# A change to a kernel

A Trainium2 kernel in raw Bass. Each change is traced through the code before it is run; then its result is given, and at the end why.

## The inputs

The reference program's inputs, by name, type and shape:

~~~text
x: float32 [2, 512, 128]
ctx_512: float32 [2, 77, 64]
L0_attn_Wqkv_w: float32 [128, 128]
L0_attn_Wqkv_b: float32 [128]
L0_attn_U: float32 [8, 32]
L0_attn_Wo_w: float32 [128, 128]
L0_xattn_Wq: float32 [128, 128]
L0_xattn_Wkv: float32 [256, 64]
L0_xattn_Wo: float32 [128, 128]
L0_ffn_w1: float32 [8, 352, 128]
L0_ffn_w2: float32 [8, 128, 352]
L0_ffn_w3: float32 [8, 352, 128]
L0_ffn_new_w1: float32 [1, 352, 128]
L0_ffn_new_w2: float32 [1, 128, 352]
L0_ffn_new_w3: float32 [1, 352, 128]
L0_ffn_gate_weight: float32 [8, 128]
L0_ffn_new_gate_weight: float32 [1, 128]
L0_ffn_gate_bias: float32 [1]
L1_attn_W_dt: float32 [128, 128]
L1_attn_b_dt: float32 [128]
L1_attn_W_B: float32 [16, 128]
L1_attn_W_C: float32 [16, 128]
L1_attn_D_param: float32 [128]
L1_attn_A_log: float32 [128, 16]
L1_attn_gamma: float32 [128]
L1_attn_beta: float32 [128]
L1_xattn_Wq: float32 [128, 128]
L1_xattn_bq: float32 [128]
L1_xattn_Wk: float32 [64, 128]
L1_xattn_bk: float32 [128]
L1_xattn_Wv: float32 [64, 128]
L1_xattn_bv: float32 [128]
L1_xattn_Wo: float32 [128, 128]
L1_xattn_bo: float32 [128]
L1_ffn_g1: float32 [128]
L1_ffn_g2: float32 [128]
L1_ffn_wq: float32 [128, 1024]
L1_ffn_wk: float32 [128, 256]
L1_ffn_wv: float32 [128, 256]
L1_ffn_wo: float32 [1024, 128]
L1_ffn_router_w: float32 [128, 8]
L1_ffn_router_b: float32 [8]
L1_ffn_w1: float32 [8, 128, 256]
L1_ffn_w2: float32 [8, 128, 256]
L1_ffn_w3: float32 [8, 256, 128]
L2_attn_WQ: float32 [128, 128]
L2_attn_bQ: float32 [128]
L2_attn_WK: float32 [128, 128]
L2_attn_bK: float32 [128]
L2_attn_WV: float32 [128, 128]
L2_attn_bV: float32 [128]
L2_attn_WO: float32 [128, 128]
L2_attn_bO: float32 [128]
L2_attn_WQr: float32 [8, 16]
L2_attn_WKr: float32 [8, 16]
L2_xattn_Wq: float32 [128, 1024]
L2_xattn_Wk: float32 [64, 1024]
L2_xattn_Wv: float32 [64, 1024]
L2_xattn_Wo: float32 [1024, 128]
L2_xattn_bo: float32 [128]
L2_ffn_router_weight: float32 [32, 128]
L2_ffn_router_bias: float32 [32]
L2_ffn_gate_w: float32 [32, 64, 128]
L2_ffn_up_w: float32 [32, 64, 128]
L2_ffn_down_w: float32 [32, 128, 64]
L2_ffn_shared_gate_w: float32 [128, 128]
L2_ffn_shared_up_w: float32 [128, 128]
L2_ffn_shared_down_w: float32 [128, 128]
L3_attn_proj: float32 [16, 8, 32]
L3_attn_w_qkv: float32 [384, 128]
L3_attn_w_out: float32 [128, 128]
L3_attn_b_out: float32 [128]
L3_attn_gamma: float32 [128]
L3_attn_beta: float32 [128]
L3_attn_w1: float32 [512, 128]
L3_attn_b1: float32 [512]
L3_attn_w2: float32 [128, 512]
L3_attn_b2: float32 [128]
L3_xattn_ln1_g: float32 [128]
L3_xattn_ln1_b: float32 [128]
L3_xattn_ln2_g: float32 [128]
L3_xattn_ln2_b: float32 [128]
L3_xattn_a1_wq: float32 [16, 128, 32]
L3_xattn_a1_wk: float32 [16, 128, 32]
L3_xattn_a1_wv: float32 [16, 128, 32]
L3_xattn_a1_li1_w: float32 [512, 128]
L3_xattn_a1_li1_b: float32 [128]
L3_xattn_a1_lnx_g: float32 [128]
L3_xattn_a1_lnx_b: float32 [128]
L3_xattn_a1_lny_g: float32 [128]
L3_xattn_a1_lny_b: float32 [128]
L3_xattn_a1_ln3_g: float32 [128]
L3_xattn_a1_ln3_b: float32 [128]
L3_xattn_a1_li2_w: float32 [128, 512]
L3_xattn_a1_li2_b: float32 [512]
L3_xattn_a1_li3_w: float32 [512, 128]
L3_xattn_a1_li3_b: float32 [128]
L3_xattn_a2_wq: float32 [16, 128, 32]
L3_xattn_a2_wk: float32 [16, 64, 32]
L3_xattn_a2_wv: float32 [16, 64, 32]
L3_xattn_a2_li1_w: float32 [512, 128]
L3_xattn_a2_li1_b: float32 [128]
L3_xattn_a2_lnx_g: float32 [128]
L3_xattn_a2_lnx_b: float32 [128]
L3_xattn_a2_lny_g: float32 [64]
L3_xattn_a2_lny_b: float32 [64]
L3_xattn_a2_ln3_g: float32 [128]
L3_xattn_a2_ln3_b: float32 [128]
L3_xattn_a2_li2_w: float32 [128, 512]
L3_xattn_a2_li2_b: float32 [512]
L3_xattn_a2_li3_w: float32 [512, 128]
L3_xattn_a2_li3_b: float32 [128]
L3_ffn_W_r: float32 [128, 128]
L3_ffn_W_k: float32 [128, 128]
L3_ffn_W_v: float32 [128, 128]
L3_ffn_mu_r: float32 [128]
L3_ffn_mu_k: float32 [128]
~~~

## The kernel

This version passes the check below. Parts that the changes do not touch are left out, as marked.

~~~python
import itertools
from collections import namedtuple
from contextlib import ExitStack
import numpy as np
import concourse.bass as bass
from concourse import mybir
from concourse.alu_op_type import AluOpType as ALU
ACT = mybir.ActivationFunctionType
F32 = mybir.dt.float32
BF16 = mybir.dt.bfloat16
U32 = mybir.dt.uint32
AX_X = mybir.AxisListType.X
P = 128
B, S = 2, 512
TOK = B * S
NT = TOK // P
ST = S // P
# ... lines 18 to 21 left out
ROUND = 1.5 * 2.0 ** 23
class Signal:
    def __init__(self, sem):
        self.sem, self.base, self.sent = sem, 0, 0
    def up(self, n=1):
        self.sent += n
        return self.sem
    def at(self, n):
        return self.base + n
def width(pack):
    return sum(cols for _, _, cols in MATRICES[pack])
# ... lines 33 to 41 left out
    def big2(self, a, n):
        return self.big[1][:, a:a + n]
# ... lines 44 to 51 left out
        at = 0
# ... lines 53 to 58 left out
        memory, at = self.memories[pack]
# ... lines 60 to 76 left out
    s.base = s.sent
    return s
def seq(eng, step, ins):
    ins.then_inc(step.up(), 1)
    eng.wait_ge(step.sem, step.sent)
# ... lines 82 to 128 left out
    dve_step = counter(c, "dve_step")
# ... lines 130 to 163 left out
def act_copy(c, dst, bias=None, scale=1.0, func=None):
# ... lines 165 to 167 left out
        return c.nc.scalar.activation(dst, bank, func or ACT.Identity, bias=0.0 if bias is None else bias, scale=scale)
    return emit
def dve_copy(c, dst, bias=None, row=None):
# ... lines 171 to 177 left out
def halves(c, products, rows, dst, bias=None, first="act"):
    other = "dve" if first == "act" else "act"
    out = []
    for half, who in ((0, first), (1, other)):
# ... lines 182 to 185 left out
Norm = namedtuple("Norm", "out eps rms second rows plain turned plain_turned", defaults=(1e-5, False, None, None, None, (), None))
Front = namedtuple("Front", "src dst bf make", defaults=(False, None))
def product_of(c, srcT, w, n=1):
    return lambda t: [(srcT[:, i, t * P:(t + 1) * P], w[:, i * P:(i + 1) * P]) for i in range(n)]
def turned_back(c, srcT):
    return product_of(c, srcT.unsqueeze(1), c.ident[:])
def copy_scaled(c, eng, dst, src, g, b):
    if g is None:
        return eng.tensor_copy(dst, src)
    if b is None:
        return eng.tensor_scalar(dst, src, g, None, ALU.mult)
    return eng.tensor_scalar(dst, src, g, b, ALU.mult, ALU.add)
class Norms:
    SUM, FRONT, TURNED = (2, 3), (4, 5), (0, 1, 6, 7)
    def __init__(self, c, product, steps, base=None, row=None, total=None, front=None, weigh=None, store=None, sums=None,
                 turned=None, fronts=None, by_halves=False):
        self.c, self.product, self.steps, self.front, self.weigh, self.store = c, product, steps, front, weigh, store
# ... lines 203 to 209 stand in the diff
        self.front_ready, self.front_act, self.front_dve, self.sum_ready, self.stats_ready, self.rstd_ready, self.shift_ready = (
            counter(c, name(x)) for x in ("front_ready", "front_act", "front_dve", "sum_ready", "stats_ready", "rstd_ready", "shift_ready"))
        self.norm_ready, self.turned_ready, self.plain_act, self.plain_dve, self.plain_turned = (counter(c, name(x)) for x in (
            "norm_ready", "turned_ready", "plain_act", "plain_dve", "plain_turned"))
        self.step = counter(c, name("norm_step"))
    def place(self, i, half):
        return half * len(self.steps) + i if self.by_halves else 2 * i + half
    def source(self, i, t):
# ... lines 218 to 241 stand in the diff
            heads_done(pe, 0)
        if self.front:
            self.turn_front(pe, 0)
            yield
            pe.wait_ge(self.front_dve.sem, self.front_dve.at(1))
        yield from self.add_up(pe, 0)
    def leave(self):
        self.FRONT, self.TURNED = (4, 6), (0, None, 6, None)
        if not self.front:
            self.SUM = (2, 5)
        return self
# ... lines 253 to 255 left out
    def product_second(self, pe):
        if self.front:
            pe.wait_ge(self.front_act.sem, self.front_act.at(1))
        yield from self.add_up(pe, 1)
    def leave_second(self, summed=False):
# ... lines 261 to 268 stand in the diff
        self.own_sum(dve, 0)
        for i, s in enumerate(self.steps):
            self.own_stats(dve, i, 0)
            if s is self.final and (self.front or self.by_halves):
# ... lines 273 to 279 stand in the diff
        for i in range(len(self.steps)):
            if i:
                self.own_stats(dve, i, 1)
# ... lines 283 to 289 stand in the diff
        if heads_done:
            heads_done(pe, 1)
        self.front_second(pe)
        for _ in self.product_second(pe):
            pass
        for pair in range(NT // 2 if final.turned else 0):
            self.turn_pair(pe, pair)
        for half in range(2 if final.plain_turned is not None else 0):
            done = self.plain_dve if half else self.plain_act
            pe.wait_ge(done.sem, done.at(1))
# ... lines 300 to 302 left out
    def turn_pair(self, pe, pair):
        c = self.c
        pe.wait_ge(self.norm_ready.sem, self.norm_ready.at(pair + 1))
        for k in range(2):
            last = c.nc.tensor.transpose(c.bank[self.TURNED[pair]][:, k * P:(k + 1) * P], self.final.out[:, 2 * pair + k, :], c.ident[:])
        last.then_inc(self.turned_ready.up(), 1)
    def move_pair(self, queue, eng, pair):
        c = self.c
        queue.wait_ge(self.turned_ready.sem, self.turned_ready.at(pair + 1))
        for dst, g, b in self.final.turned:
            d, src = dst[:, 2 * pair * P:2 * (pair + 1) * P], c.bank[self.TURNED[pair]][:, 0:2 * P]
            if eng is c.nc.vector:
                copy_scaled(c, eng, d, src, g, b)
            elif g is None:
# ... lines 317 to 331 stand in the diff
                last = scalar.copy(d, src)
            else:
                last = scalar.activation(d, src, ACT.Identity, bias=0.0 if b is None else b, scale=g)
        last.then_inc(self.moved.up(), 1)
# ... lines 336 to 356 left out
    def turn_plain(self, pe, half):
        c, done = self.c, self.plain_dve if half else self.plain_act
        pe.wait_ge(done.sem, done.at(1))
# ... lines 360 to 362 left out
    def move_plain(self, queue, copy, half):
        queue.wait_ge(self.plain_turned.sem, self.plain_turned.at(half + 1))
        copy(self.final.plain_turned[:, half * S:(half + 1) * S], self.c.bank[self.FRONT[half]][:, :])
    def scale(self, i, t):
# ... lines 367 to 381 stand in the diff
        for t in self.tiles(half):
            last = vector.bn_stats(c.stats[:, t, :], self.source(i, t))
        seq(dve, step, last)
        for t in self.tiles(half):
            last = vector.bn_aggr(mv[:, t, :], c.stats[:, t, :])
        seq(dve, step, last)
        var = mv[:, ts, 1]
        if s.rms:
            seq(dve, step, vector.tensor_tensor(mv[:, ts, 0], mv[:, ts, 0], mv[:, ts, 0], ALU.mult))
            seq(dve, step, vector.tensor_tensor(var, var, mv[:, ts, 0], ALU.add))
        if s.second is None:
            vector.tensor_scalar(var, var, s.eps, None, ALU.add).then_inc(self.stats_ready.up(), 1)
        else:
            vector.tensor_scalar(c.spread[:, half, 0, :], var, s.eps, None, ALU.add)
            vector.tensor_scalar(c.spread[:, half, 1, :], var, 1.0 + s.second, s.eps * s.second, ALU.mult, ALU.add).then_inc(
                self.stats_ready.up(), 1)
        if s.rows:
            for t in self.tiles(half):
                last = vector.scalar_tensor_tensor(out=s.out[:, t, :], in0=self.source(i, t), scalar=mv[:, t, 0:1], in1=s.rows[0],
                                                   op0=ALU.subtract, op1=ALU.mult)
            seq(dve, step, last)
    def own_norm(self, dve, i, half):
        c, s, step = self.c, self.steps[i], self.step
        vector, mv = c.nc.vector, c.mv
        dve.wait_ge(self.rstd_ready.sem, self.rstd_ready.at(self.place(i, half) + 1))
        if s.plain is not None and (half == 0 or s is not self.final):
            vector.scalar_tensor_tensor(out=c.shift[:, half, :], in0=mv[:, half * ST:(half + 1) * ST, 0], scalar=-1.0,
                                        in1=c.both[:, half, 0, :], op0=ALU.mult, op1=ALU.mult).then_inc(self.shift_ready.up(), 1)
        for t in self.tiles(half):
            if s.rows:
                b = s.rows[1] if len(s.rows[1].shape) == 2 else s.rows[1][:, t, :]
                last = vector.scalar_tensor_tensor(out=s.out[:, t, :], in0=s.out[:, t, :], scalar=self.scale(i, t), in1=b,
                                                   op0=ALU.mult, op1=ALU.add)
            elif s.rms:
                last = vector.tensor_scalar(s.out[:, t, :], self.source(i, t), self.scale(i, t), None, ALU.mult)
            else:
                last = vector.tensor_scalar(s.out[:, t, :], self.source(i, t), mv[:, t, 0:1], self.scale(i, t), ALU.subtract, ALU.mult)
            if s is self.final and t % 2:
# ... lines 420 to 429 stand in the diff
                    heads_done(dve, 0)
                self.front.make(dve, self.step, 0).then_inc(self.front_made.up(), 1)
            dve.wait_ge(self.front_ready.sem, self.front_ready.at(1))
            vector.tensor_copy(self.front.dst[:, 0:S], self.front_bank(0)[:, 0:S]).then_inc(self.front_dve.up(), 1)
    def dve_rest(self, dve, heads_done=None):
        c, final, n = self.c, self.final, len(self.steps)
        vector = c.nc.vector
        if self.front and self.front.make:
            if heads_done:
                heads_done(dve, 1)
            self.front.make(dve, self.step, 1).then_inc(self.front_made.up(), 1)
        for half in range(2):
# ... lines 442 to 458 left out
    def powers(self, pool):
        for i in range(len(self.steps)):
            for half in range(2):
                self.power(pool, i, half)
    def powers_of(self, pool, half):
        for i in range(len(self.steps)):
            self.power(pool, i, half)
    def power(self, pool, i, half):
        c, ts = self.c, slice(half * ST, (half + 1) * ST)
        pool.wait_ge(self.stats_ready.sem, self.stats_ready.at(self.place(i, half) + 1))
        if self.steps[i].second is None:
            power = c.nc.gpsimd.tensor_tensor(c.rstd[:, ts], c.mv[:, ts, 1], c.minus_half[:, 0:ST], ALU.pow)
        else:
            power = c.nc.gpsimd.tensor_tensor(c.both[:, half], c.spread[:, half], c.minus_half[:, 0:2 * ST].rearrange("p (z t) -> p z t", z=2),
                                              ALU.pow)
        power.then_inc(self.rstd_ready.up(), 1)
    def act_rest(self, act):
        c, final = self.c, self.final
# ... lines 477 to 487 left out
        for pair in range(3 if final.turned else 0):
# ... lines 489 to 518 left out
def row_attention(c, key_tiles, dk, queries, keys, vop, scale, Y, mask=None, projections=(), needs=None, finish=None, defer=False,
                  prior=None, early=0, late=0, ones=None, loads=(), dense=0, pace=1):
# ... lines 521 to 527 stand in the diff
    W = P // HB
    turned = dk == 8
    M = dk + 1 if turned else dk
    nkt, klen, pairs, NEP = len(key_tiles), sum(key_tiles), HB // 2, 4
    groups = [(b, k) for b in range(B) for k in range(HEADS // HB)]
    NG = len(groups)
    R = NG * nkt
    packed = ST * klen <= S
    units = [(j, tl) for tl in ([list(range(ST))] if packed else [[t] for t in range(ST)]) for j in range(HB)]
    U = len(units)
    per_round, NU = U // nkt, U * NG
    halved = HB == 2
    added_up = halved and nkt > 1
# ... lines 541 to 544 left out
    turn_after = 4 if added_up else 3
    later = turn_after + (2 if nkt > 1 else 1)
    RING = [c.bank[0], c.bank[1], c.bank[7]] if turned else [c.bank[0], c.bank[1]]
    NR = len(RING)
# ... lines 549 to 551 left out
    MX = c.MX[:, :, 0:HB]
    NM = c.NM.rearrange("p z t (j r) -> p z t j r", j=HB)
    (ring_ready, ring_free, negmax_ready, score_ready, exp_ready, value_ready, out_moved, inverse_ready, masked_ready, cleared, room_cleared,
     projected, project_free, dve_step, added, den_ready, den_moved, ones_ready) = (counter(c, n) for n in (
         "ring_ready", "ring_free", "negmax_ready", "score_ready", "exp_ready", "value_ready", "out_moved", "inverse_ready",
         "masked_ready", "cleared", "room_cleared", "projected", "project_free", "dve_step", "added", "den_ready", "den_moved", "ones_ready"))
    filled, emptied = itertools.count(), itertools.count()
# ... lines 559 to 568 left out
    def summed(r):
        return r // batch_rounds if 0 <= r < R and r % batch_rounds == batch_rounds - 1 else None
# ... lines 571 to 585 left out
        _, rows, cols = projections[n][:3]
        return c.bank[project_banks[n]][0:rows, 0:cols]
    def project(pe, n):
        products, _, _, _, after = projections[n]
# ... lines 590 to 654 left out
        pair = r * pairs + j // 2
# ... lines 656 to 715 left out
    def turn_sums(pe, s):
# ... lines 717 to 722 left out
        if n >= NR:
            pe.wait_ge(ring_free.sem, ring_free.at(n - NR + 1))
        for t in range(ST):
            last = nc.tensor.transpose(RING[n % NR][:, t * P:(t + 1) * P], OT[:, s % 2, t * P:(t + 1) * P], c.ident[:])
        last.then_inc(ring_ready.up(), 1)
    def spread_inverses(pe, g):
        n = spread[g] = next(filled)
        pe.wait_ge(inverse_ready.sem, inverse_ready.at(g // per_batch + 1))
        pe.wait_ge(ring_free.sem, ring_free.at(n - NR + 1))
        for t in range(ST):
            last = nc.tensor.transpose(RING[n % NR][:, t * P:(t + 1) * P], c.RW[:, g % 2, t, :], c.ident[:])
        last.then_inc(ring_ready.up(), 1)
    def heads_done(pe, b):
# ... lines 736 to 741 stand in the diff
        bank = RING[n % NR]
        dve.wait_ge(ring_ready.sem, ring_ready.at(n + 1))
# ... lines 744 to 746 left out
        if packed:
            src, dst = bank[:, 0:ST * klen].rearrange("p (t m) -> p t m", t=ST), MX[:, u // U % 2, j, :]
        else:
            src, dst = bank[:, 0:last_key(tl[0])], MX[:, u // U % 2, j, tl[0]:tl[0] + 1]
        nc.vector.tensor_reduce(dst, src, AX_X, ALU.max).then_inc(ring_free.up(), 1)
        return n
    def negmax(dve, g, n):
        dve.wait_ge(ring_free.sem, ring_free.at(n + 1))
        m = MX[:, g % 2].rearrange("p j t -> p t j")
        if turned:
            row = c.RW[:, g % 2].rearrange("p t (j w) -> p t j w", j=HB)[:, :, :, 8]
            if g == 0:
                dve.wait_ge(room_cleared.sem, room_cleared.at(1))
            nc.vector.tensor_scalar(row, m, -1.0, None, ALU.mult).then_inc(negmax_ready.up(), 1)
            return
        hi, lo = NM[:, g % 2, :, :, 0], NM[:, g % 2, :, :, 1]
        seq(dve, dve_step, nc.vector.scalar_tensor_tensor(out=hi, in0=m, scalar=-2.0, in1=m, op0=ALU.mult, op1=ALU.add))
        nc.vector.scalar_tensor_tensor(out=lo, in0=m, scalar=-1.0, in1=hi, op0=ALU.mult, op1=ALU.subtract).then_inc(negmax_ready.up(), 1)
# ... lines 765 to 807 left out
        last = nc.scalar.copy(place(g), OV[:, :])
# ... lines 809 to 816 left out
    with nc.Block() as block:
        @block.tensor
        def _(pe):
            for pack in loads:
                pe.wait_ge(c.loaded[pack], 16)
            if prior:
# ... lines 823 to 830 left out
                if not prior.begun:
                    prior.turn_half(pe, 0)
                    prior.await_moved(pe, 0)
# ... lines 834 to 849 left out
                first += 2
# ... lines 851 to 857 stand in the diff
                    scores(pe, r)
# ... lines 859 to 878 left out
                    masked_values(pe, r - 1)
# ... lines 880 to 886 stand in the diff
            if finish and not defer:
# ... lines 888 to 919 left out
        def _(dve):
# ... lines 921 to 932 left out
            if turned and prior:
                prior.await_moved(dve, 1)
                clear()
            move_negmax(dve, 0)
            for r in range(R + later):
# ... lines 938 to 950 left out
                    n = reduce_max(dve, u)
# ... lines 952 to 958 stand in the diff
        @block.gpsimd
        def _(pool):
# ... lines 961 to 964 left out
            if prior and not prior.begun:
# ... lines 966 to 972 stand in the diff
                    continue
                pool.wait_ge(exp_ready.sem, exp_ready.at(r + 1))
                if i == 1:
# ... lines 976 to 979 left out
                    nc.gpsimd.tensor_tensor(total[:, :, first:], whole[:, :, first:], w[:, :, first:], ALU.add).then_inc(added.up(), 1)
                else:
                    pool.wait_ge(added.sem, added.at(g * (nkt - 1) + i - 1))
                    nc.gpsimd.tensor_tensor(total[:, :, first:], total[:, :, first:], w[:, :, first:], ALU.add).then_inc(added.up(), 1)
# ... lines 984 to 989 stand in the diff
                nc.gpsimd.tensor_tensor(EM[pair % NEP], E[pair % NEP][:, :, i * P:(i + 1) * P], hidden, ALU.mult).then_inc(
                    masked_ready.up(), 1)
# ... lines 992 to 998 stand in the diff
    seq(dve, step, vector.tensor_scalar(amax[:, ts], amax[:, ts], 1e-6, None, ALU.max))
    seq(dve, step, vector.reciprocal(r7[:, ts], amax[:, ts]))
    for t in range(half * ST, (half + 1) * ST):
        last = vector.tensor_scalar(t1[:, t, :], src[:, t, :], r7[:, t:t + 1], 7.0, ALU.mult, ALU.mult)
# ... lines 1003 to 1009 stand in the diff
    proj, amax = c.Y8, c.amax
    room_ready, ident_ready, rows_ready, total_ready, sign_ready, sign_turned, sign_moved, heads_ready = (counter(c, n) for n in (
        "room_ready", "ident_ready", "tern_rows", "tern_total", "tern_sign", "tern_turned", "sign_moved", "heads_ready"))
    quantised, q_turned, q_moved, product_ready, projected, keys_rotated, keys_cut_act, keys_cut_dve, queries_rotated = (counter(c, n) for n in (
        "quantised", "q_turned", "q_moved", "product_ready", "values_made", "keys_rotated", "keys_cut_act", "keys_cut_dve", "queries_rotated"))
    turned_ready, act_freed, dve_freed = (counter(c, n) for n in ("turned_ready", "act_freed", "dve_freed"))
    step, pool_step = counter(c, "dve_step"), counter(c, "pool_step")
# ... lines 1017 to 1022 left out
    Q, K = heads_8(c, S)
    K = K.rearrange("p k t -> p (k t)")
# ... lines 1025 to 1038 left out
        t1, t2 = (view(p5[:, ts, :, :, k]) for k in range(2))
# ... lines 1040 to 1045 left out
    with nc.Block() as block:
# ... lines 1047 to 1104 left out
        def _(act):
# ... lines 1106 to 1118 left out
            for u in range(0, KU, 2):
                act.wait_ge(turned_ready.sem, turned_ready.at(u + 1))
                nc.scalar.copy(K[:, u * S:(u + 1) * S], c.bank[u][:, :]).then_inc(act_freed.up(), 1)
            act.wait_ge(turned_ready.sem, turned_ready.at(KU + 1))
# ... lines 1123 to 1126 left out
        def _(dve):
            dve.wait_ge(c.loaded["const"], 16)
            vector.tensor_copy(c.ident_bf[:], c.m("ident"))
# ... lines 1130 to 1133 left out
            for z in range(2):
# ... lines 1135 to 1141 stand in the diff
            seq(dve, step, vector.tensor_scalar(thr[:, 1, :], c.bank[0][:, 0:2], -0.05 / P, None, ALU.mult))
            for z in range(2):
                vector.tensor_scalar(above[:, z, :], w[:, z, :], thr[:, 0, z:z + 1], None, ALU.is_ge)
# ... lines 1145 to 1151 stand in the diff
            vector.tensor_scalar(c.minus_later[:], c.m("later"), -1.0, None, ALU.mult)
# ... lines 1153 to 1155 left out
            vector.tensor_copy(c.pick.rearrange("p j m -> p (j m)"), c.m("pick"))
# ... lines 1157 to 1192 left out
def tiles_of(c, w, src, dst, k, half, bias=None, after=None):
    d = dst[:, k, half * S:(half + 1) * S]
    return ([(w[:, k * P:(k + 1) * P], src[:, half * S:(half + 1) * S])], P, S, act_copy(c, d, bias=bias), after)
def context_tile(c, w, src, dst, k, bias=None):
    return ([(w[:, k * P:(k + 1) * P], src)], P, B * SK, act_copy(c, dst[:, k], bias=bias), None)
def natural(c, srcT, w, dst, width, row=None):
    n = srcT.shape[1]
    products = [(srcT, w)] + ([] if row is None else [(c.ones[0:1, 0:n], row[0:1])])
    return (products, n, w.shape[1], lambda act, bank: c.nc.scalar.copy(dst, bank.rearrange("p (h d) -> p h d", d=width)), None)
def heads_8(c, klen):
    Q = c.big1(0, 4 * TOK).rearrange("p (k t) -> p k t", k=4)
    K = c.big1(4 * TOK, 4 * B * klen).rearrange("p (k t) -> p k t", k=4)
    return Q, K
def attention_8(c, key_tiles, scale, chunked=False, **kwargs):
    single = len(key_tiles) == 1
    klen = sum(key_tiles)
    Q, K = heads_8(c, klen)
# ... lines 1210 to 1233 left out
def layer0_attention(c):
    nc = c.nc
    amax = c.amax
    Q, K = heads_8(c, S)
    projections = [tiles_of(c, c.headmat, c.q32[:, 0], Q, k, half) for half in range(2) for k in range(4)]
    def weigh(dve, step, half, psum):
        ts = slice(half * ST, (half + 1) * ST)
        for t in range(half * ST, (half + 1) * ST):
            last = nc.vector.scalar_tensor_tensor(out=c.total[:, t, :], in0=psum[:, t % ST * P:(t % ST + 1) * P],
                                                  scalar=amax[:, t:t + 1], in1=c.alpha[:, 1, :], op0=ALU.mult, op1=ALU.mult)
        seq(dve, step, last)
# ... lines 1245 to 1252 stand in the diff
        @block.gpsimd
        def _(pool):
            c.nc.gpsimd.memset(ap, value)
def cross_attention_8(c, wq, wk, wv, wo, bq, bk, bv, bo, norm, **kwargs):
    ctxT = c.m("ctxT")[0:CTX]
    Q, K = heads_8(c, SK)
# ... lines 1259 to 1264 left out
    return attention_8(c, [SK], 8.0 ** -0.5, projections=projections, needs=needs, ones=v[:, :, :, 8], early=6, late=10, dense=10,
                       finish=lambda: Norms(c, product_of(c, c.yT8, wo), [norm], c.X, row=bo, front=Front(c.Y8, c.yT8[:, 0])), **kwargs)
# ... lines 1267 to 1269 left out
    return Norms(c, turned_back(c, c.outT), [step], base, sums=(7, 2), turned=(7, None, 6, None), fronts=(7, 4))
def moe(c, srcT, router, E, parts, picks, fill, mix, outT, routing, prior, own, loads=(), context=None, pass_on=None, load=()):
# ... lines 1272 to 1278 left out
    N, LAG = len(steps), 10
# ... lines 1280 to 1284 left out
    G, U, CW, ACC = c.bank[0:2], c.bank[2:4], c.bank[4:6], c.bank[6]
# ... lines 1286 to 1294 left out
    with nc.Block() as block:
# ... lines 1296 to 1302 left out
        def _(pe):
            def up(s):
                half, k = steps[s]
                w1, w3, _, _ = parts[k]
                m = w1.shape[1]
                x = srcT[:, half * S:(half + 1) * S]
                if s >= 2:
                    pe.wait_ge(multiplied.sem, multiplied.at(s - 1))
                nc.tensor.matmul(G[s % 2][0:m, :], w1, x, start=True, stop=True).then_inc(gate_ready.up(), 1)
                nc.tensor.matmul(U[s % 2][0:m, :], w3, x, start=True, stop=True).then_inc(gate_ready.up(), 1)
# ... lines 1313 to 1318 left out
            def spread_weights(s):
# ... lines 1320 to 1326 left out
                nc.tensor.matmul(CW[i % 2][0:pick.shape[1], :], pick, c.cwT[:, half * S:(half + 1) * S], start=True, stop=True).then_inc(
# ... lines 1328 to 1342 left out
                last.then_inc(logits_ready.up(), 1)
# ... lines 1344 to 1367 stand in the diff
                if context and s >= BESIDE:
# ... lines 1369 to 1400 left out
        @block.scalar
# ... lines 1402 to 1408 stand in the diff
                for i in range(2):
# ... lines 1410 to 1441 left out
        def _(dve):
# ... lines 1443 to 1454 left out
            def weight(s):
# ... lines 1456 to 1458 left out
                    return
# ... lines 1460 to 1466 stand in the diff
            for s in range(N + LAG):
# ... lines 1468 to 1497 left out
                    own.move_plain(dve, nc.vector.tensor_copy, 1)
# ... lines 1499 to 1505 stand in the diff
# ... lines 1506 to 1511 left out
    ts = slice(tiles[0], tiles[-1] + 1)
# ... lines 1513 to 1522 left out
    ts = slice(tiles[0], tiles[-1] + 1)
    for t in tiles:
        last = nc.vector.max(c.top_v[:, t, :], values[:, t, 0:E])
# ... lines 1526 to 1528 left out
        last = nc.vector.max_index(c.top_i[:, t, :], c.top_v[:, t, :], values[:, t, 0:E])
# ... lines 1530 to 1535 left out
    nc, step = c.nc, counter(c, "dve_step")
# ... lines 1537 to 1540 left out
        ts = slice(tiles[0], tiles[-1] + 1)
# ... lines 1542 to 1547 left out
        mine, other, total, inverse = sel[:, ts], oh[:, ts], c.small8[:, 0, ts], c.small8[:, 1, ts]
# ... lines 1549 to 1569 left out
        first, last = a // L0HID, (a + m - 1) // L0HID
# ... lines 1571 to 1574 left out
        prior, experts_norm(c, Norm(c.XN, second=1e-5, plain=c.X, turned=[(c.xnT, c.col("L1_attn_gamma"), c.col("L1_attn_beta"))],
                                    plain_turned=c.XT), c.X), loads=["moe0"], load=["moe1", "turned"])
def layer1_scan(c):
    nc = c.nc
    vector, scalar = nc.vector, nc.scalar
    N = 16
# ... lines 1581 to 1586 left out
    pick = c.big3(0, N * P)[0:96].bitcast(BF16).rearrange("p (n m) -> p n m", n=2 * N)
    a, bx, h, ch = (c.big3(2048 + 1024 * i, TOK).rearrange("p (z t) -> p z t", z=2) for i in range(4))
    step, act_step = counter(c, "dve_step"), counter(c, "act_step")
    (dt_made, bc_made, weights_ready, diag_ready, pick_made, abs_ready, dt_read, neg_ready, soft_ready, bc_dve, bc_act, part_off, dt_ready, in_ready,
     driven, a_ready, decay_used, ch_ready, summed) = (counter(c, n) for n in (
         "dt_made", "bc_made", "weights_ready", "diag_ready", "pick_made", "abs_ready", "dt_read", "neg_ready", "soft_ready", "bc_dve", "bc_act",
         "part_off", "dt_ready", "in_ready", "driven", "a_ready", "decay_used", "ch_ready", "sum_done"))
# ... lines 1594 to 1743 left out
    product_ready, terms_ready, sum_ready = (counter(c, n) for n in ("product_ready", "terms_ready", "sum_ready"))
# ... lines 1745 to 1777 left out
    prior = row_attention(c, [P] * ST, 64, lambda b, k: y[:, k, b * S:(b + 1) * S], lambda b, k: K[:, k % 2, b * S:(b + 1) * S],
                  lambda b, h, i: V[:, b * ST + i, h % 4, 0:64], 0.125, y, mask="causal",
                  projections=[natural(c, nT[:, t * P:(t + 1) * P], c.m("wv"), V[:, t], 64) for t in range(NT)], defer=True,
                  finish=lambda: Norms(c, product_of(c, y, c.m("wo"), 8), [Norm(c.XN, eps=1e-6, rms=True, turned=[(hT, c.col("L1_ffn_g2"), None)])],
                                       c.X))
    E = L1E
    step = counter(c, "dve_step")
# ... lines 1785 to 1790 left out
        half, ts = tiles[0] // ST, slice(tiles[0], tiles[-1] + 1)
        v = lambda i: s_(i)[:, ts]
        first, second, room1, room2, mine = oh1[:, ts], oh2[:, ts], tmp1[:, ts], tmp2[:, ts], cum[:, ts]
        bank = c.bank[7][:, 0:NT * 32].rearrange("p (t e) -> p t e", t=NT)[:, ts, 0:E]
# ... lines 1795 to 1876 left out
        Routing(score, choose, count, added_base), prior, own, pass_on=PassOn(turn_own, add_own), load=["moe2", "l3"])
    return own
def layer2_attention(c, prior):
# ... lines 1880 to 1882 left out
    V = c.VH[:, 0:NT * HEADS * 9].rearrange("p (t h e) -> p t h e", t=NT, h=HEADS)
# ... lines 1884 to 1903 left out
def layer2_cross(c, prior):
    y = c.big1(0, 8 * TOK).rearrange("p (k t) -> p k t", k=8)
    V = c.VH[0:SK, 0:B * HEADS * 64].rearrange("p (b h e) -> p b h e", b=B, h=HEADS)
    ctxT = c.m("ctxT")[0:CTX]
    K = c.big3(4 * TOK, 8 * B * SK).rearrange("p (k t) -> p k t", k=8)
# ... lines 1909 to 1965 left out
def layer2_moe(c, prior):
    nc, step = c.nc, counter(c, "dve_step")
    E, NG, PG = L2E, 4, 8
# ... lines 1969 to 2035 left out
def feed_forward(c, prior, srcT, w1, b1, own, beside, ahead=None):
# ... lines 2037 to 2041 left out
    with nc.Block() as block:
        @block.tensor
        def _(pe):
            def up(half):
                for u in range(4 * half, 4 * half + 4):
                    if u >= 2:
                        pe.wait_ge(h_ready.sem, h_ready.at(u - 1))
                    k = units[u][1]
                    nc.tensor.matmul(banks[u % 2][:, :], w1[:, k * P:(k + 1) * P], srcT[:, half * S:(half + 1) * S], start=True, stop=True).then_inc(
                        up_ready.up(), 1)
            prior.front_second(pe)
# ... lines 2053 to 2062 stand in the diff
            for _ in own.add_up(pe, 0):
                pass
            prior.await_moved(pe, 1)
# ... lines 2066 to 2071 left out
        @block.scalar
# ... lines 2073 to 2079 stand in the diff
                    nc.scalar.activation(h[:, k, half * S:(half + 1) * S], banks[u % 2][:, :], ACT.Gelu, bias=b1[:, k:k + 1], scale=1.0).then_inc(
                        h_ready.up(), 1)
            for half in range(1 if own.begun else 2):
                own.plain_step(act, half)
# ... lines 2084 to 2090 stand in the diff
            beside(dve, step)
            own.first_half(dve)
            if not own.begun:
                for _ in own.second_half(dve):
# ... lines 2095 to 2101 stand in the diff
            for half in range(1 if own.begun else 2):
                own.powers_of(pool, half)
def layer3_attention(c, left):
# ... lines 2105 to 2108 left out
    V = c.VH[:, 0:NT * 4 * 33].rearrange("p (t h e) -> p t h e", t=NT, h=4)
# ... lines 2110 to 2113 left out
    w, proj, mask = c.m("L3_wqkvT"), c.m("L3_proj"), c.m("block_kv")
# ... lines 2115 to 2117 left out
    Z, IN, KV, NUM = [c.bank[i] for i in (0, 1, 7)], [c.bank[3], c.bank[5]], [c.bank[4], c.bank[6]], [c.bank[3], c.bank[5]]
# ... lines 2119 to 2358 left out
def layer3_ffn(c, left, out_dram):
# ... lines 2360 to 2363 left out
    K, R = [c.bank[0], c.bank[3]], [c.bank[1], c.bank[7]]
    def weigh(dve, step, half, bank):
        ts = slice(half * ST, (half + 1) * ST)
        dve.wait_ge(r_ready.sem, r_ready.at(half + 1))
        seq(dve, step, nc.vector.tensor_tensor(c.total[:, ts, :], bank.rearrange("p (t f) -> p t f", t=ST), r[:, ts, :], ALU.mult))
        return nc.vector.tensor_tensor(c.total[:, ts, :], c.total[:, ts, :], c.X[:, ts, :], ALU.add)
# ... lines 2370 to 2429 left out
def decoder(nc, dram, out_dram):
    with ExitStack() as ctx:
# ... lines 2432 to 2480 left out
        bf = lambda ap: ap.bitcast(BF16)
# ... lines 2482 to 2487 left out
        c.Y8f, c.Y8 = c.big2(3 * TOK, TOK), c.big2(3 * TOK, TOK).rearrange("p (t f) -> p t f", t=NT)
# ... lines 2489 to 2494 stand in the diff
        c.cwT = bf(c.big3(0, TOK // 2))[0:96]
# ... lines 2496 to 2506 left out
        psum = c.ps("banks", [P, 8 * 512])
# ... lines 2508 to 2512 left out
        def load(sp):
            sp.dma_start(c.X[:], x_in).then_inc(x_loaded, 16)
# ... lines 2515 to 2656 left out
~~~

## The check

Each version is built for the chip and then run in the instruction-level simulator with its race detector on. The run must end, and the outputs must be finite and agree with the reference within bounds. A version can fail by a data race, a semaphore race, a deadlock, NaN or inf, wrong values, a read of memory that it has not written, or a refusal by the build. The simulator fills memory that was never written with NaN and refuses most reads of bytes that still belong to an earlier tile. The race detector takes semaphore waits and drains, with what follows from them, as order. Queue order serves between TensorE's matmuls and transposes, except in the row-tile case below; on another engine it does not order a compute instruction's write after an earlier compute instruction's read, whatever the distance. It also counts as data races, when nothing orders them, two engines on one PSUM bank and 32-partition quadrant, reads included; two matmuls from different row tiles of one tiling mode into one bank and quadrant; and two Pool instructions in which different Q7 cores both read or both write the same 16 partitions, the cores being counted from each operand's start partition. A wait on an engine's compute instruction covers its earlier compute instructions. Most reads of SBUF or PSUM bytes last written under another tensor's name are refused, padding included.

## Change 1, to the kernel above

~~~diff
--- before.py
+++ after.py
@@ -203,7 +203,7 @@
         self.base, self.row, self.total = base, row, c.total if total is None else total
         self.final = steps[-1]
         self.SUM, self.TURNED, self.FRONT = sums or self.SUM, turned or self.TURNED, fronts or self.FRONT
-        self.by_halves, self.begun, self.summed = by_halves, False, False
+        self.by_halves, self.begun, self.summed, self.inside = by_halves, False, False, False
         c.norms_made += 1
         name = lambda x: f"{x}_{c.norms_made % 2}"
         self.front_made, self.moved = counter(c, name("front_made")), counter(c, name("turned_moved"))
@@ -218,24 +218,29 @@
         return (self.steps[i - 1].out if i else self.total)[:, t, :]
     def tiles(self, half):
         return range(half * ST, (half + 1) * ST)
+    def nth(self, half):
+        return half + 1 - self.inside
     def front_bank(self, half):
         return (self.c.banks_bf if self.front.bf else self.c.bank)[self.FRONT[half]]
-    def turn_front(self, pe, half):
+    def turn_front(self, pe, half, bank=None, done=None):
         c = self.c
         if self.front.make:
             pe.wait_ge(self.front_made.sem, self.front_made.at(half + 1))
+        if bank is None:
+            bank = self.front_bank(half)
         for k, t in enumerate(self.tiles(half)):
-            last = c.nc.tensor.transpose(self.front_bank(half)[:, k * P:(k + 1) * P], self.front.src[:, t, :],
-                                         c.ident_bf[:] if self.front.bf else c.ident[:])
-        last.then_inc(self.front_ready.up(), 1)
-    def add_up(self, pe, half):
+            last = c.nc.tensor.transpose(bank[:, k * P:(k + 1) * P], self.front.src[:, t, :], c.ident_bf[:] if self.front.bf else c.ident[:])
+        last.then_inc((done or self.front_ready).up(), 1)
+    def add_up(self, pe, half, bank=None, done=None):
         c = self.c
+        if bank is None:
+            bank = c.bank[self.SUM[half]]
         for k, t in enumerate(self.tiles(half)):
             products = self.product(t)
             for i, (lhsT, rhs) in enumerate(products):
-                last = c.nc.tensor.matmul(c.bank[self.SUM[half]][:, k * P:(k + 1) * P], lhsT, rhs, start=(i == 0), stop=(i == len(products) - 1))
+                last = c.nc.tensor.matmul(bank[:, k * P:(k + 1) * P], lhsT, rhs, start=(i == 0), stop=(i == len(products) - 1))
             if k == ST - 1:
-                last.then_inc(self.sum_ready.up(), 1)
+                last.then_inc((done or self.sum_ready).up(), 1)
             yield
     def pe_first(self, pe, heads_done=None):
         if heads_done:
@@ -261,8 +266,12 @@
         self.begun, self.summed = True, summed
         self.TURNED = (self.TURNED[0], None, 6, None)
         return self
+    def go_inside(self):
+        self.inside = self.begun = True
+        self.FRONT, self.SUM, self.TURNED = (None, 6), (None, 6), (None, None, 6, None)
+        return self
     def await_moved(self, eng, half):
-        eng.wait_ge(self.moved.sem, self.moved.at(half + 1))
+        eng.wait_ge(self.moved.sem, self.moved.at(self.nth(half)))
     def first_half(self, dve):
         if self.front and self.front.make:
             self.front.make(dve, self.step, 1).then_inc(self.front_made.up(), 1)
@@ -273,7 +282,9 @@
                 self.own_sum(dve, 1)
             self.own_norm(dve, i, 0)
     def second_half(self, dve):
-        if not self.front and not self.by_halves and not self.summed:
+        if self.inside and self.front and self.front.make:
+            self.front.make(dve, self.step, 1).then_inc(self.front_made.up(), 1)
+        if self.inside or not self.front and not self.by_halves and not self.summed:
             self.own_sum(dve, 1)
         self.own_stats(dve, 0, 1)
         yield
@@ -283,7 +294,7 @@
             self.own_norm(dve, i, 1)
     def move_front(self, act):
         if self.front:
-            act.wait_ge(self.front_ready.sem, self.front_ready.at(2))
+            act.wait_ge(self.front_ready.sem, self.front_ready.at(self.nth(1)))
             self.c.nc.scalar.copy(self.front.dst[:, S:2 * S], self.front_bank(1)[:, 0:S]).then_inc(self.front_act.up(), 1)
     def pe_rest(self, pe, heads_done=None):
         c, final = self.c, self.final
@@ -317,15 +328,20 @@
                 eng.copy(d, src)
             else:
                 eng.activation(d, src, ACT.Identity, bias=0.0 if b is None else b, scale=g)
-    def turn_half(self, pe, half):
+    def turn_half(self, pe, half, bank=None, done=None):
         c = self.c
         pe.wait_ge(self.norm_ready.sem, self.norm_ready.at(2 * half + 2))
+        if bank is None:
+            bank = c.bank[self.TURNED[2 * half]]
         for k, t in enumerate(self.tiles(half)):
-            last = c.nc.tensor.transpose(c.bank[self.TURNED[2 * half]][:, k * P:(k + 1) * P], self.final.out[:, t, :], c.ident[:])
-        last.then_inc(self.turned_ready.up(2), 2)
+            last = c.nc.tensor.transpose(bank[:, k * P:(k + 1) * P], self.final.out[:, t, :], c.ident[:])
+        if done:
+            last.then_inc(done.up(), 1)
+        else:
+            last.then_inc(self.turned_ready.up(2), 2)
     def move_half(self, act, half):
         scalar = self.c.nc.scalar
-        act.wait_ge(self.turned_ready.sem, self.turned_ready.at(2 * half + 2))
+        act.wait_ge(self.turned_ready.sem, self.turned_ready.at(2 * self.nth(half)))
         for dst, g, b in self.final.turned:
             d, src = dst[:, half * S:(half + 1) * S] if len(dst.shape) == 2 else dst[:, half, :], self.c.bank[self.TURNED[2 * half]][:, :]
             if g is None:
@@ -367,15 +383,17 @@
         if self.steps[i].second is not None:
             return self.c.both[:, t // ST, 1, t % ST:t % ST + 1]
         return self.c.rstd[:, t:t + 1]
-    def own_sum(self, dve, half):
+    def own_sum(self, dve, half, bank=None, done=None):
         vector, ts = self.c.nc.vector, slice(half * ST, (half + 1) * ST)
-        dve.wait_ge(self.sum_ready.sem, self.sum_ready.at(half + 1))
+        if bank is None:
+            dve.wait_ge(self.sum_ready.sem, self.sum_ready.at(self.nth(half)))
+            bank = self.c.bank[self.SUM[half]]
         if self.weigh:
-            seq(dve, self.step, self.weigh(dve, self.step, half, self.c.bank[self.SUM[half]]))
+            seq(dve, done or self.step, self.weigh(dve, self.step, half, bank))
             return
         base = self.base if self.row is None else self.total
-        psum = self.c.bank[self.SUM[half]].rearrange("p (t f) -> p t f", t=ST)
-        seq(dve, self.step, vector.tensor_tensor(self.total[:, ts, :], psum, base[:, ts, :], ALU.add))
+        psum = bank.rearrange("p (t f) -> p t f", t=ST)
+        seq(dve, done or self.step, vector.tensor_tensor(self.total[:, ts, :], psum, base[:, ts, :], ALU.add))
     def own_stats(self, dve, i, half):
         c, s, ts, step = self.c, self.steps[i], slice(half * ST, (half + 1) * ST), self.step
         vector, mv = c.nc.vector, c.mv
@@ -420,10 +438,13 @@
                 last.then_inc(self.norm_ready.up(), 1)
         if s is not self.final:
             seq(dve, step, last)
+    def take_row(self, dve):
+        if self.row is not None:
+            seq(dve, self.step, self.c.nc.vector.tensor_tensor(self.total[:], self.base[:], self.row.unsqueeze(1).broadcast_to([P, NT, P]),
+                                                               ALU.add))
     def dve_first(self, dve, heads_done=None):
         vector = self.c.nc.vector
-        if self.row is not None:
-            seq(dve, self.step, vector.tensor_tensor(self.total[:], self.base[:], self.row.unsqueeze(1).broadcast_to([P, NT, P]), ALU.add))
+        self.take_row(dve)
         if self.front:
             if self.front.make:
                 if heads_done:
@@ -521,7 +542,7 @@
     nc = c.nc
     finish = finish and finish()
     if defer:
-        finish.leave()
+        finish.leave().go_inside()
     if not prior:
         early = late = 0
     HB = 2 if dk == 64 else 4
@@ -736,6 +757,56 @@
         g = (b + 1) * NG // B - 1
         item = sums_turned[g] if turned else spread[g]
         pe.wait_ge(ring_free.sem, ring_free.at(item + 1))
+    first_written = NG // B * nkt - 1 + (turn_after if turned else later)
+    at_front = first_written + 1
+    at_sum = at_front + (1 if finish and finish.front else 0)
+    at_norm = at_sum + (2 if nkt > 1 else 1)
+    at_turn = at_norm + 1
+    norm_item = {}
+    def fill_item(pe, kind):
+        n = next(filled)
+        norm_item[kind] = n
+        if n >= NR:
+            pe.wait_ge(ring_free.sem, ring_free.at(n - NR + 1))
+        return RING[n % NR]
+    def first_half_filled(pe, r):
+        if r == at_front and finish.front:
+            if not finish.front.make:
+                heads_done(pe, 0)
+            bank = fill_item(pe, "front")
+            finish.turn_front(pe, 0, bank[:, 0:S // 2].bitcast(BF16) if finish.front.bf else bank, ring_ready)
+        if r == at_sum:
+            if finish.front:
+                pe.wait_ge(ring_free.sem, ring_free.at(norm_item["front"] + 1))
+            else:
+                heads_done(pe, 0)
+            for _ in finish.add_up(pe, 0, fill_item(pe, "sum"), ring_ready):
+                pass
+        if r == at_turn:
+            finish.turn_half(pe, 0, fill_item(pe, "turned"), ring_ready)
+    def empty_item(dve):
+        n = next(emptied)
+        dve.wait_ge(ring_ready.sem, ring_ready.at(n + 1))
+        return RING[n % NR]
+    def first_half_emptied(dve, r):
+        if r == first_written:
+            finish.take_row(dve)
+            if finish.front and finish.front.make:
+                finish.front.make(dve, finish.step, 0).then_inc(finish.front_made.up(), 1)
+        if r == at_front and finish.front:
+            bank = empty_item(dve)
+            src = bank[:, 0:S // 2].bitcast(BF16) if finish.front.bf else bank
+            nc.vector.tensor_copy(finish.front.dst[:, 0:S], src[:, 0:S]).then_inc(ring_free.up(), 1)
+        if r == at_sum:
+            finish.own_sum(dve, 0, empty_item(dve), ring_free)
+            finish.own_stats(dve, 0, 0)
+        if r == at_norm:
+            finish.own_norm(dve, 0, 0)
+        if r == at_turn:
+            bank = empty_item(dve)
+            for dst, g, b in finish.final.turned:
+                last = copy_scaled(c, nc.vector, dst[:, 0:S], bank[:, :], g, b)
+            last.then_inc(ring_free.up(), 1)
     def reduce_max(dve, u):
         j, tl = units[u % U]
         n = next(emptied)
@@ -851,7 +922,7 @@
             turn_negmax(pe, 0)
             if projections:
                 pe.wait_ge(project_free.sem, project_free.at(len(projections)))
-            product = finish.pe_first(pe, heads_done) if finish else iter(())
+            product = finish.pe_first(pe, heads_done) if finish and not defer else iter(())
             for r in range(R + later):
                 soon, rest = ahead(r)
                 if r < R:
@@ -880,7 +951,9 @@
                 if not turned and summed(r - later) is not None:
                     for x in range(per_batch):
                         spread_inverses(pe, summed(r - later) * per_batch + x)
-                if r == R or r == R + 1 and added_up or r > R and summed(r - turn_after) is not None:
+                if defer:
+                    first_half_filled(pe, r)
+                elif r == R or r == R + 1 and added_up or r > R and summed(r - turn_after) is not None:
                     next(product, None)
             for _ in product:
                 pass
@@ -952,7 +1025,9 @@
                 if not turned and summed(r - later) is not None:
                     for x in range(per_batch):
                         normalise(dve, summed(r - later) * per_batch + x)
-                if finish and r == R:
+                if defer:
+                    first_half_emptied(dve, r)
+                elif finish and r == R:
                     finish.dve_first(dve, heads_done)
             if finish and not defer:
                 finish.dve_rest(dve, heads_done)
@@ -966,7 +1041,11 @@
                 prior.powers_of(pool, 0)
             if prior:
                 prior.powers_of(pool, 1)
+            if defer and not added_up and mask != "future":
+                finish.power(pool, 0, 0)
             for r in range(R if added_up else 0):
+                if defer and r == at_sum + 1:
+                    finish.power(pool, 0, 0)
                 g, i = r // nkt, r % nkt
                 w, first, total = E[r % NEP], start(i), c.added
                 if i == 0:
@@ -984,6 +1063,8 @@
             hidden = c.key_later[:].unsqueeze(1).broadcast_to([P, 2, P])
             for pair in range(R * pairs if mask == "future" else 0):
                 i = tile(pair // pairs)
+                if defer and pair == (at_sum + 1) * pairs:
+                    finish.power(pool, 0, 0)
                 pool.wait_ge(exp_ready.sem, exp_ready.at(pair + 1))
                 if pair >= NEP:
                     pool.wait_ge(value_ready.sem, value_ready.at((pair - NEP) // pairs + 1))
@@ -992,7 +1073,7 @@
             if finish and not defer:
                 finish.powers(pool)
     return finish if defer else None
-def quantised_half(c, dve, step, src, half):
+def quantised_half(c, dve, step, src, half, dst):
     vector, ts = c.nc.vector, slice(half * ST, (half + 1) * ST)
     t1, r7, amax = c.total, c.rstd, c.amax
     seq(dve, step, vector.tensor_reduce(amax[:, ts], src[:, ts, :], AX_X, ALU.max, apply_absolute_value=True))
@@ -1003,7 +1084,7 @@
     vector.tensor_scalar(amax[:, ts], amax[:, ts], 1.0 / 7.0, None, ALU.mult)
     seq(dve, step, last)
     seq(dve, step, vector.tensor_scalar(t1[:, ts, :], t1[:, ts, :], ROUND, ROUND - 8.0, ALU.add, ALU.max))
-    return vector.tensor_scalar(c.q_bf[:, ts, :], t1[:, ts, :], ROUND, 7.0, ALU.subtract, ALU.min)
+    return vector.tensor_scalar(dst[:, ts, :], t1[:, ts, :], ROUND, 7.0, ALU.subtract, ALU.min)
 def begin(c, x_loaded, vectors_loaded, load):
     nc = c.nc
     vector = nc.vector
@@ -1135,7 +1216,7 @@
                 last = vector.tensor_scalar(diag[:, z, :], c.ident[:], rows[:, z:z + 1], None, ALU.mult)
             last.then_inc(rows_ready.up(), 1)
             dve.wait_ge(x_loaded, 16)
-            quantised_half(c, dve, step, c.X, 0).then_inc(quantised.up(), 1)
+            quantised_half(c, dve, step, c.X, 0, c.q_bf).then_inc(quantised.up(), 1)
             dve.wait_ge(total_ready.sem, total_ready.at(1))
             vector.tensor_copy(c.alpha.rearrange("p z m -> p (z m)"), c.bank[1][:, 0:2 * P])
             vector.tensor_scalar(thr[:, 0, :], c.bank[0][:, 0:2], 0.05 / P, None, ALU.mult)
@@ -1145,7 +1226,7 @@
                 last = vector.tensor_scalar(below[:, z, :], w[:, z, :], thr[:, 1, z:z + 1], None, ALU.is_le)
             seq(dve, step, last)
             vector.tensor_tensor(above, above, below, ALU.subtract).then_inc(sign_ready.up(), 1)
-            quantised_half(c, dve, step, c.X, 1).then_inc(quantised.up(), 1)
+            quantised_half(c, dve, step, c.X, 1, c.q_bf).then_inc(quantised.up(), 1)
             dve.wait_ge(sign_turned.sem, sign_turned.at(1))
             vector.tensor_copy(c.signT.rearrange("p z m -> p (z m)"), signs[:, 0:2 * P]).then_inc(sign_moved.up(), 1)
             vector.tensor_copy(c.key_later[:], c.m("later"))
@@ -1245,8 +1326,8 @@
         return nc.vector.tensor_tensor(c.total[:, ts, :], c.total[:, ts, :], c.X[:, ts, :], ALU.add)
     return attention_8(c, [P] * ST, 8.0 ** -0.5, chunked=True, projections=projections, defer=True, dense=2,
                 needs={(b, k): b * 4 + k + 1 for b in range(B) for k in range(4)},
-                finish=lambda: Norms(c, product_of(c, c.qT_bf[:].unsqueeze(1), c.signT[:, 1, :]), [Norm(c.X, turned=[(c.XT, None, None)])],
-                                     front=Front(c.q_bf, c.qT_bf, True, lambda dve, step, half: quantised_half(c, dve, step, c.Y8, half)),
+                finish=lambda: Norms(c, product_of(c, c.yqT_bf[:].unsqueeze(1), c.signT[:, 1, :]), [Norm(c.X, turned=[(c.XT, None, None)])],
+                                     front=Front(c.yq_bf, c.yqT_bf, True, lambda dve, step, half: quantised_half(c, dve, step, c.Y8, half, c.yq_bf)),
                                      weigh=weigh))
 def fill(c, ap, value):
     with c.nc.Block() as block:
@@ -1344,24 +1425,16 @@
             for pack in loads:
                 pe.wait_ge(c.loaded[pack], 16)
             prior.front_second(pe)
-            product = prior.product_second(pe)
-            if prior.front:
-                for _ in product:
-                    pass
-                for _ in range(5):
-                    nc.tensor.matmul(c.bank[5][:, :], c.ident_bf[:], c.pick.rearrange("p j m -> p (j m)"), start=True, stop=True)
-            else:
-                for _ in range(ST - 1):
-                    next(product)
-            prior.turn_half(pe, 0)
-            for _ in product:
-                pass
             for s in range(N + LAG + 1):
+                if s == 1:
+                    for _ in prior.product_second(pe):
+                        pass
                 if s == 6:
                     prior.turn_half(pe, 1)
                 for i in range(2):
                     if s == ROUTE[i]:
-                        prior.await_moved(pe, i)
+                        if i:
+                            prior.await_moved(pe, 1)
                         logits(i)
                 if s < N:
                     up(s)
@@ -1402,7 +1475,6 @@
         def _(act):
             prior.move_front(act)
             fill().then_inc(pick_ready.up(), 1)
-            prior.move_half(act, 0)
             for s in range(N + LAG + 1):
                 if s == 6:
                     prior.move_half(act, 1)
@@ -1460,7 +1532,6 @@
                 dve.wait_ge(raw_ready.sem, raw_ready.at(s + 1))
                 dve.wait_ge(cw_made.sem, cw_made.at(cw_no[s] + 1))
                 nc.vector.tensor_tensor(hid[0:m, s % NB, :], hid[0:m, s % NB, :], CW[cw_no[s] % 2][0:m, :], ALU.mult).then_inc(weighted.up(), 1)
-            prior.first_half(dve)
             norm = prior.second_half(dve)
             choices = [routing.choose(dve, parts_cleared, range(i * ST, (i + 1) * ST)) for i in range(2)]
             chosen = None
@@ -1499,7 +1570,7 @@
         @block.gpsimd
         def _(pool):
             nc.gpsimd.memset(c.cw_parts[:], 0.0).then_inc(parts_cleared.up(), 1)
-            prior.powers(pool)
+            prior.powers_of(pool, 1)
             pool.wait_ge(prior.norm_ready.sem, prior.norm_ready.at(4))
             routing.besides(pool)
             own.power(pool, 0, 0)
@@ -2053,10 +2124,12 @@
             product = prior.product_second(pe)
             for _ in range(ST if prior.front else ST - 1):
                 next(product)
-            prior.turn_half(pe, 0)
+            if not prior.begun:
+                prior.turn_half(pe, 0)
             for _ in product:
                 pass
-            prior.await_moved(pe, 0)
+            if not prior.begun:
+                prior.await_moved(pe, 0)
             up(0)
             prior.turn_half(pe, 1)
             pe.wait_ge(h_ready.sem, h_ready.at(4))
@@ -2073,7 +2146,8 @@
         def _(act):
             prior.move_front(act)
             for half in range(2):
-                prior.move_half(act, half)
+                if half or not prior.begun:
+                    prior.move_half(act, half)
                 for u in range(4 * half, 4 * half + 4):
                     k = units[u][1]
                     act.wait_ge(up_ready.sem, up_ready.at(u + 1))
@@ -2084,7 +2158,8 @@
                 own.move_half(act, half)
         @block.vector
         def _(dve):
-            prior.first_half(dve)
+            if not prior.begun:
+                prior.first_half(dve)
             for _ in prior.second_half(dve):
                 pass
             dve.wait_ge(prior.norm_ready.sem, prior.norm_ready.at(4))
@@ -2095,7 +2170,7 @@
                     pass
         @block.gpsimd
         def _(pool):
-            for half in range(2):
+            for half in range(1 if prior.begun else 0, 2):
                 prior.powers_of(pool, half)
             if ahead:
                 ahead(pool)
@@ -2489,6 +2564,7 @@
         c.nT = c.big2(2 * TOK, TOK)
         c.q32 = c.big2(2 * TOK, TOK).rearrange("p (k t) -> p k t", k=1)
         c.yT8 = c.big1(0, TOK).rearrange("p (k t) -> p k t", k=1)
+        c.yq_bf, c.yqT_bf = bf(c.big2(2 * TOK, TOK // 2)).rearrange("p (t f) -> p t f", t=NT), bf(c.big2(5 * TOK // 2, TOK // 2))
         c.q_bf, c.qT_bf = bf(c.big1(6 * TOK, TOK // 2)).rearrange("p (t f) -> p t f", t=NT), bf(c.big1(7 * TOK, TOK // 2))
         c.moe_sg = c.big1(0, TOK).rearrange("p (z t) -> p z t", z=2)
         c.outT, c.xnT = c.big2(TOK, TOK), c.big2(0, TOK)
~~~

### Trace

1. The hunks in order.
 - `Norms.__init__`, `nth`: an `inside` flag lowers half 1's counts by one.
 - `turn_front`, `add_up`, `turn_half`, `own_sum`: optional `bank` and `done`.
 - `go_inside`: FRONT, SUM and TURNED for half 1 become bank 6.
 - `second_half`: makes the front and the sum of half 1 when inside.
 - `take_row`: split out of `dve_first`.
 - `row_attention`: a deferred finish runs half 0 through RING, with `ring_ready` and `ring_free`. Pool gets `finish.power(pool, 0, 0)` at three possible places.
 - `quantised_half`: gains `dst`. Layer 0 uses `yq_bf`, `yqT_bf` at `big2` 2·TOK to 3·TOK.
 - `moe`, `feed_forward`: the half-0 work of a deferred prior is removed.

2. Counts when inside. Half 0 increments `ring_ready` instead of `sum_ready`, `front_ready` and `turned_ready`. Half 1 therefore waits at `at(self.nth(1))` = 1 for sum and front, and at 2 for `turned_ready`, which `up(2)` raises by 2. `moved` rises once, matching `at(1)`. `norm_ready`, `stats_ready`, `rstd_ready` and `front_made` still see both halves: 4, 2, 2 and 2. These agree.

3. Rounds for layer 0. Its Q and K views hold four groups per batch, and the key tiles give `nkt` = 4, so `NG` = 8 and `R` = 32. With `turned`, HB = 4, so `added_up` is false, `turn_after` = 3 and `later` = 5. Then `first_written` = 4·4-1+3 = 18, front 19, sum 20, norm 22, turn 23, all below `R + later` = 37. The mask is not "future" here, so Pool issues its power before any pair. DVE's `own_norm` at round 22 needs only its own stats of round 20 to be behind it, so no cycle appears there.

4. Rounds for layer 1, dk 64. Eight groups per batch of 4 rounds give `first_written` = 31+6 = 37, sum 38, norm 40 and turn 41. Pool's power precedes its round 39. DVE posts stats at 38 and wants `rstd_ready` at 40, so the order is consistent.

5. Does a norm item upset the ring count? Each item takes one `next(filled)` on PE and one `next(emptied)` on DVE, at the end of the same round. Each gives one `ring_ready` and one `ring_free`: the front by its copy, the sum by `seq(dve, done or self.step, ...)`, the turn by its last copy. `fill_item` waits for slot n-NR. In layer 0's `weigh`, the read of PSUM ends in its own `seq`, so `ring_free` rises after it. The ring hazard closes.

6. New memory. `yq_bf` is 512 words at 2·TOK and `yqT_bf` is the next 512; both lie over `q32`, inside the same `big` tensor. The last readers of `q32` are the projections. PE passes `project_free.at(len(projections))` before the loop, and DVE's later ring waits follow that. Old `q_bf` at 6·TOK lies inside live K (4·TOK to 8·TOK), so the move is needed and sound. The bf16 view `bank[:, 0:S // 2].bitcast(BF16)` gives 512 elements in one bank; the transposes are of even count from aligned starts, as the Trainium skill's PSUM page requires.

7. Same-engine order at round 18. Before, `dve_first` ran `heads_done(dve, 0)` ahead of `self.front.make(dve, self.step, 0)`. That wait is `pe.wait_ge(ring_free.sem, ring_free.at(item + 1))` on the batch's last item, and it holds for the engine passed in. The new lines are `finish.take_row(dve)` and then `finish.front.make(dve, finish.step, 0)`. Layer 0 has `row` None, so `take_row` emits nothing. `make` begins with `tensor_reduce(amax[:, ts], src[:, ts, :], ...)` on `c.Y8`, tiles 0 to 3, whose last columns the same round's head write delivers on DVE. Is there still a wait between?

8. The Trainium skill's VectorE page says that the drain between operations does not make a same-engine read-after-write safe; for the check a wait or an explicit drain is needed. `make` has its first `seq` only after that reduce. The PE side does wait, through `front_made`, but that follows the read.

9. Could an intervening `reduce_max` cover it? The line just before the deferred hook is `n = reduce_max(dve, u)`, which waits on `ring_ready` for item n+1. PE's fill of that item waited only for `ring_free` of n-NR+1, with NR = 3. So only a third or later unit after the head write would carry the order back to DVE. A round has 16/4 = 4 units, split into `soon` and `rest`. The split and the place of the turned normalise are left out, so coverage is possible but not shown. The dropped explicit wait is shown. The suspicion stays open, on the failing side.

10. In `moe`, PE's `prior.front_second(pe)` precedes the loop, and half 1's `make` now sits in the generator `second_half`. Were the prior's front given a `make`, DVE would have to advance `norm` before waiting for `up(0)`; otherwise PE and DVE would block each other. The lines that advance it are left out. If it is advanced in round 0, then the bank-6 turn, ACT's copy, the `s == 1` sum, and DVE's `own_sum` follow without a cycle.

11. Half 0 of XT is read by `up(0)` with no wait, since `await_moved(pe, 0)` is gone. It was written in an earlier Block. `product_second` without a front already reads attention output from that Block with no printed wait, so order across Blocks is used; its mechanism is not printed. Bank 6 serves front, sum and turn in series, through `front_act`, `sum_ready`, `norm_ready` and `moved`.

12. `dst[:, 0:S]` assumes a two-dimensional target; `move_pair` slices the same way. The allocation of `hT` is left out, so its overlap with live keys cannot be tested. In `feed_forward` the half-0 turn, move, stats and powers are skipped together.

13. Ranking. First met is the unguarded DVE read of `c.Y8` at round 18 of layer 0, where the wait that once stood before `make` has gone; later ring waits may cover it. Second is the generator order in `moe`, a possible deadlock on unseen lines. All counts agree. The forecast is a data race on Y8, held with moderate confidence.

Verdict before the run: it fails with a data race (chance of passing: 42 in 100).

### Result

The version failed with a data race.

~~~text
RaceCondition: Single-core race (core 0)
READ(big2) without proper synchronization with prior op WRITE(big2) which is DVE instruction #186, but this READ is only synchronized with DVE instructions through #185.
Prior Instruction I-1551 : DVE TensorTensor wait:S[dve_step]>=22 out=[dt.float32@big2_set+3168:[[4096, 128], [128, 4], [1, 32]]] in=[dt.float32@banks_set:[[4096, 128], [32, 16], [1, 8]], dt.float32@reciprocals_set+16:[[32, 128], [1, 16], [0, 8]]] op=AluOpType.mult  update:S[ring_free]++1
Current Instruction I-1556 : DVE TensorReduce out=[dt.float32@amax_set:[[8, 128], [1, 4]]] in=[dt.float32@big2_set+3072:[[4096, 128], [128, 4], [1, 128]]] op=AluOpType.max axis=AxisListType.X apply_absolute_value=True  update:S[norm_step_1]++1
~~~

## Trying a fix

Step 7 found it: I-1551, DVE #186, is the last head write of the first batch into `c.Y8`; I-1556, the `tensor_reduce` in `make`, has order only through #185. `heads_done(dve, 0)` must precede `make`; it waits for the `ring_free` count that I-1551 raises.

~~~diff
--- before.py
+++ after.py
@@ -793,4 +793,5 @@
             finish.take_row(dve)
             if finish.front and finish.front.make:
+                heads_done(dve, 0)
                 finish.front.make(dve, finish.step, 0).then_inc(finish.front_made.up(), 1)
         if r == at_front and finish.front:
~~~

The restored wait puts I-1551's completion before the first read of `c.Y8`. That write already stands earlier in DVE's stream, so the wait cannot block on later work, and no count changes. PE is traced first, so `sums_turned` is filled. The main risk is a fault hidden behind this one, such as the left-out advance of `norm` in `moe`; that keeps the forecast moderate. Chance of passing: 69 in 100.

The patched version passed the check.

The pass confirms that the restored `heads_done(dve, 0)` closes this race, and that no later fault that the check can find, in `moe` or elsewhere, was hidden behind it; the patched version was not run on a chip. That `sums_turned` is filled while PE is traced, and names the item that I-1551 frees, rests on lines left out; the pass bears it out. The patch cures the fault: by the message, nothing else orders the read of `c.Y8` after I-1551. Nothing of the change is given up, and DVE's work on half 0 stays in its round.

## Why change 1 failed

The rule is the check's and that of the Trainium skill's VectorE page: neither VectorE's queue order nor the pipeline DRAIN after each of its operations makes a same-engine read-after-write safe. Before the change, `dve_first` called `heads_done(dve, 0)` ahead of `make`. The chip may be exposed too: that page measured a copy reading the last columns of the previous output stale. One intervening DVE op removed that; what runs between here is not printed, so actual harm is unclear.

The trace in hindsight. Steps 7 and 8 decided it. Step 9's doubt, whether a `reduce_max` wait carries the order, is settled by the message: none does.

Step 9's "The line just before the deferred hook is `n = reduce_max(dve, u)`" is inexact: the three lines of the `normalise` loop stand between it and `if defer:`, but under `if not turned`, so layer 0 skips them.

The key-tile count in step 3 and the claim in step 7 that the same round writes the last columns leaned on lines partly left out; the message bears out that those columns are written, though not the round. Step 10's possible deadlock in `moe` rested on unseen lines; the patched version leaves `moe` as the change made it and passes, so the simulator meets none there.

To carry over. When a deferred path takes over work from a routine such as `dve_first`, list each wait that routine made and the accesses it covered, and check that each is still covered. A VectorE read of bytes that an earlier VectorE instruction wrote needs a semaphore wait or an explicit drain in front of it that covers the write, directly or through other waits.
